# A change to a kernel

A Trainium2 kernel in Tile for eight cores. Each change is traced through the code before it is run; then its result is given, and at the end why.

## The inputs

From the reference program:

~~~python
kernel_name = 'mk_decoder_preln_d1_seqx_r4_683c66'
~~~

The reference program's inputs, by name, type and shape, before any split over the cores:

~~~text
x: bfloat16 [32, 128, 256]
ctx_1024: bfloat16 [32, 128, 256]
L0_attn_Wq: bfloat16 [256, 256]
L0_attn_bq: bfloat16 [256]
L0_attn_Wk: bfloat16 [256, 256]
L0_attn_bk: bfloat16 [256]
L0_attn_Wv: bfloat16 [256, 256]
L0_attn_bv: bfloat16 [256]
L0_attn_Wo: bfloat16 [256, 256]
L0_attn_bo: bfloat16 [256]
L0_xattn_Wq: bfloat16 [256, 256]
L0_xattn_Wk: bfloat16 [256, 256]
L0_xattn_Wv: bfloat16 [256, 256]
L0_ffn_w1_w: bfloat16 [1024, 256]
L0_ffn_w1_s: bfloat16 [1024]
L0_ffn_w2_w: bfloat16 [1024, 256]
L0_ffn_w2_s: bfloat16 [1024]
L0_ffn_h1_w: bfloat16 [1024, 1024]
L0_ffn_h1_s: bfloat16 [1024]
L0_ffn_h2_w: bfloat16 [1024, 1024]
L0_ffn_h2_s: bfloat16 [1024]
L0_ffn_w3_w: bfloat16 [256, 1024]
L0_ffn_w3_s: bfloat16 [256]
~~~

## The kernel

This version passes the check below. Parts that the changes do not touch are left out, as marked.

~~~python
from contextlib import ExitStack
from concourse import mybir
F32 = mybir.dt.float32
BF16 = mybir.dt.bfloat16
ACT = mybir.ActivationFunctionType
ALU = mybir.AluOpType
AX = mybir.AxisListType
ENG = mybir.EngineType
GROUPS = [list(range(8))]
EIGHT = ("core_a", "core_b", "hbm")
NB = 4
def input_shard_spec():
    rows = (EIGHT, None)
    vec = (EIGHT,)
    return {
# ... lines 16 to 19 left out
        "L0_ffn_h1_w": rows,
        "L0_ffn_h2_w": rows,
        "L0_ffn_w3_w": rows,
        "L0_ffn_w1_s": vec,
        "L0_ffn_w2_s": vec,
        "L0_ffn_h1_s": vec,
# ... lines 26 to 45 stand in the diff
        self.rels, self.slot, self.t = 0, None, None
# ... lines 47 to 138 stand in the diff
                    cost += 108
                rows = o.rows
# ... lines 141 to 172 stand in the diff
        for d in o.deps:
            if d.eng != o.eng:
                t = max(t, d.end + (0 if d.eng == "X" else 350 if d.eng == "WIRE" or o.eng == "WIRE" else 190))
            elif o.eng not in ("PE", "WIRE"):
                t = max(t, d.end + 125)
        return t
def kernel(tc, ins, outs):
# ... lines 180 to 183 left out
    def idle(slot, n):
        t = pp.tile([128, 512], F32, name="idle", tag=f"p{slot}", bufs=1)
        for _ in range(n):
            pe.matmul(t[:, 0:128], lhsT=zeros["w"][:], rhs=zeros["w"][:], start=True, stop=True)
    plan = Plan(idle)
    op = plan.op
    with ExitStack() as stack:
# ... lines 191 to 198 left out
        class Buf:
            def __init__(self, shape, dtype, name, bufs):
                self.args = (shape, dtype, name, bufs)
                self.t = None
            def __getitem__(self, k):
                if self.t is None:
                    shape, dtype, name, bufs = self.args
# ... lines 206 to 213 left out
        bias = single([128, 3, 256], BF16, "bias")
# ... lines 215 to 223 left out
        x_bf = single([128, NB, 256], BF16, "x_bf")
        ctx_bf = single([128, NB, 256], BF16, "ctx_bf")
        wnat, nat, came = {}, {}, {}
# ... lines 227 to 243 left out
        bo = single([128, 256], BF16, "bo")
# ... lines 245 to 251 left out
        bv = single([128, 256], BF16, "bv")
# ... lines 253 to 268 left out
        v1 = [single([128, 16, 17], BF16, f"v1_{b}") for b in range(NB)]
        v2 = [single([128, 16, 17], BF16, f"v2_{b}") for b in range(NB)]
        negm = [single([128, 4, 32], BF16, f"negm{i}") for i in range(2 * NB)]
        def mk_band():
# ... lines 273 to 275 left out
        def mk_par():
            dve.tensor_reduce(out=par[:], in_=band[:].rearrange("p j a d -> p a j d"), axis=AX.XY, op=ALU.add)
            dve.tensor_scalar(out=parq[:], in0=par[:], scalar1=0.25, scalar2=None, op0=ALU.mult)
        def mk_causal():
# ... lines 280 to 282 left out
        def mk_ones():
            for t in v1 + v2:
                pool.memset(t[:, :, 16:17], 1.0)
        def mk_sel(j):
            def f():
                if j == 0:
                    pool.memset(esel[:], 0.0)
                pool.affine_select(out=esel[:], in_=esel[:], compare_op=ALU.not_equal, fill=1.0,
                                   base=-32 * j, pattern=[[-1, 4], [0, 128]], channel_multiplier=1)
            return f
        def mk_negm():
# ... lines 294 to 325 stand in the diff
        h1a = single([128, 8, 8, 128], BF16, "h1_all")
        h2m = single([128, 8, 128], BF16, "h2_mine")
        h2a = single([128, 8, 8, 128], BF16, "h2_all")
        w3m = single([128, 8, 32], BF16, "w3_mine")
        w3a = single([128, 8, 8, 32], BF16, "w3_all")
        y = single([128, NB, 256], BF16, "y")
# ... lines 332 to 339 left out
        link, landed = {}, []
        def open_link():
            link["cc"] = stack.enter_context(
                tc.collective(replica_groups=GROUPS, shared_outs=[d for d, _ in shared], sems=len(shared)))
        def send(i):
            cc = link["cc"]
# ... lines 346 to 353 stand in the diff
                if extra is None:
# ... lines 355 to 366 stand in the diff
                        for kb in range(2):
                            c = (w * 2 + kb) * 128
# ... lines 369 to 392 stand in the diff
            rs = Buf([128, 1], F32, "rs", 4)
            xn = Buf([128, 256], BF16, "xn", 4)
            def stats():
                dve.bn_stats(out=st[:], in_=src)
            def aggr():
                dve.bn_aggr(out=mv[:], in_=st[:])
            def eps():
                dve.tensor_scalar(out=ve[:], in0=mv[:, 1:2], scalar1=1e-5, scalar2=None, op0=ALU.add)
            def rstd():
                pool.tensor_tensor(out=rs[:], in0=ve[:], in1=halfneg[:], op=ALU.pow)
# ... lines 403 to 421 stand in the diff
                          start=(kb == 0), stop=(kb == 1 and bi is None))
            if bi is not None:
                pe.matmul(ps[:, 0:256], lhsT=ones[:], rhs=bias[:, bi, :], start=False, stop=True)
        def chan_major(ps, col, xT, w, bi=None):
            for mb in range(2):
                dst = ps[:, col + mb * 128 : col + mb * 128 + 128]
                for kb in range(2):
                    pe.matmul(dst, lhsT=w(kb, mb), rhs=xT[:, kb, :],
                              start=(kb == 0), stop=(kb == 1 and bi is None))
                if bi is not None:
                    pe.matmul(dst, lhsT=bias[:, bi, mb * 128 : mb * 128 + 128], rhs=ones[:], start=False, stop=True)
        def plain(n):
# ... lines 434 to 441 stand in the diff
                chan_major(bk, 0, cT, plain("xattn_Wk"))
            def even():
                (dve.tensor_scalar_mul if ("kT", b) in ON_DVE else act.mul)(flat(kT[:, b, 0]), bk[:, 0:256], 0.25)
            def odd():
                if ("kT1", b) in ON_DVE:
                    dve.tensor_scalar(out=flat(kT[:, b, 1]), in0=bk[:, 0:256], scalar1=parq[:, 1:2], scalar2=None, op0=ALU.mult)
                else:
                    act.mul(out=flat(kT[:, b, 1]), in_=bk[:, 0:256], mul=parq[:, 1:2])
# ... lines 450 to 463 stand in the diff
                    if first:
                        psum(o)
                    for blk in range(2):
                        for pr in range(2):
                            h, c = blk * 8 + j * 2 + pr, (blk * 2 + pr) * 128
                            pe.matmul(o[:, h * 17 : h * 17 + 17], lhsT=pts[j][:, c : c + 128],
                                      rhs=v[:, h, :], start=True, stop=True)
# ... lines 471 to 484 stand in the diff
            qm = Buf([128, 2, 128], BF16, "qm", 3)
            def mqk():
                psum(q)
                chan_major(q, 0, xT, plain("attn_Wq"), 0)
                chan_major(q, 256, xT, plain("attn_Wk"), 1)
            def mv():
                psum(sv)
                tok_major(sv, xT, "attn_Wv", 2 if V_BIAS[b] == "e" else None)
            def vadd(eng, src):
                return lambda: eng.tensor_tensor(out=v1[b][:, :, 0:16], in0=heads(src()), in1=heads(bv[:]), op=ALU.add)
            def phi():
                dve.scalar_tensor_tensor(out=flat(qk[:]), in0=e[:], scalar=1.0, in1=q[:], op0=ALU.min, op1=ALU.max)
            def odd():
                if b in ODD_ACT:
# ... lines 499 to 520 stand in the diff
                    for p in range(2):
                        for j in range(4):
                            if blk == 0 and p == 0:
                                psum(sb[j])
                            g = slice(32 * j, 32 * j + (32 if p else 16))
                            c = (blk * 2 + p) * 128
# ... lines 527 to 537 stand in the diff
                return lambda: act.copy(out=flat(pts[j][:]), in_=sb[j][:])
            def on_sbuf(j):
                return lambda: dve.tensor_tensor(out=flat(pts[j][:]), in0=flat(pts[j][:]), in1=flat(causal[:]), op=ALU.mult)
            def on_pool(j):
                return lambda: pool.affine_select(out=pts[j][:], in_=pts[j][:], compare_op=ALU.is_ge, fill=0.0,
                                                  base=0, pattern=[[0, 4], [1, 128]], channel_multiplier=-1)
            done = {}
            for how in "pds":
                for j in range(4):
# ... lines 547 to 559 stand in the diff
                def __init__(self, p):
# ... lines 561 to 568 stand in the diff
            def floor():
                dve.tensor_scalar(out=den[:], in0=hv(o)[:, :, 16:17], scalar1=1e-6, scalar2=None, op0=ALU.add)
            def inv():
                dve.reciprocal(out=rec[:], in_=den[:])
# ... lines 573 to 605 stand in the diff
                    for p in range(2):
                        for j in range(4):
                            if blk == 0 and p == 0:
                                psum(sb[j])
                            g = slice(32 * j, 32 * j + (32 if p else 16))
# ... lines 611 to 623 stand in the diff
                    return lambda: dve.tensor_reduce(out=nm[:, j, 0:4], in_=sb[j][:].rearrange("p (s k) -> p s k", s=4),
                                                     axis=AX.X, op=ALU.max, negate=True)
                tb = Bank("mm", BF16)
                nmT = Buf([128, 128], BF16, "nmT", 3)
                def mt():
                    psum(tb)
                    pe.transpose(tb[:, 0:128], flat(nm[:]), ident[:])
                def scores():
# ... lines 632 to 638 left out
                def shift():
                    for s in range(4):
                        for j in js:
                            g = slice(32 * j, 32 * j + 32)
                            pe.matmul(ab[j][:, s * 128 : s * 128 + 128], lhsT=esel[g, s, :], rhs=nmT[g, :],
# ... lines 644 to 660 stand in the diff
                dve.reciprocal(out=rec[:], in_=hv(o)[:, :, 16:17])
            def norm():
                dve.tensor_tensor(out=heads(ao[:]), in0=hv(o)[:, :, 0:16],
                                  in1=rec[:].broadcast_to([128, 16, 16]), op=ALU.mult)
# ... lines 665 to 675 stand in the diff
            hB = single([128, 8, 128], BF16, f"hB{b}")
# ... lines 677 to 683 stand in the diff
                    psum(ps)
                    for i in range(2):
                        for w in range(2):
                            c = (w * 2 + i) * 128
                            for kb in range(2):
                                pe.matmul(ps[:, c : c + 128], lhsT=fa[:, m0 + i, w, kb, :], rhs=x3T[:, b, kb, :],
                                          start=(kb == 0), stop=(kb == 1))
                def half():
                    dve.scalar_tensor_tensor(out=flat(t[:]), in0=flat(g[:]), scalar=1.0, in1=ps[:, 0:256],
                                             op0=ALU.add, op1=ALU.mult)
                def gate():
                    dve.tensor_tensor(out=flat(hA[:, m0 : m0 + 2, :]), in0=ps[:, 256:512], in1=flat(t[:]), op=ALU.mult)
                def up():
# ... lines 697 to 711 stand in the diff
                    def mm(k0, ps=ps, m0=m0):
                        def fn():
                            if k0 == 0:
                                psum(ps)
                            for i in range(4):
                                for kb in (k0, k0 + 1):
                                    pe.matmul(ps[:, i * 128 : i * 128 + 128], lhsT=wa[:, m0 + i, kb, :], rhs=src[:, kb, :],
                                              start=(kb == 0 and i == 0), stop=(kb == 7 and i == 3))
                        return fn
                    def gelu(ps=ps, m0=m0):
# ... lines 722 to 734 stand in the diff
                    def fn():
                        if k0 == 0:
                            psum(ps)
                        for kb in range(k0, k1):
                            pe.matmul(ps[:, 0 : c1 - c0], lhsT=hC[:, kb, :], rhs=w3a[:, c0 // 32 : c1 // 32, kb, :],
                                      start=(kb == 0), stop=(kb == 7))
                    return fn
                def add(ps=ps, c0=c0, c1=c1):
                    dve.tensor_tensor(out=y[:, b, c0:c1], in0=ps[:, 0 : c1 - c0], in1=x2[:, b, c0:c1], op=ALU.add)
                def give(i=i, c0=c0, c1=c1):
                    send(4 + b + i)
# ... lines 746 to 756 stand in the diff
        prep("attn_Wo", "Wo")
        prep("xattn_Wk", "xWk")
        prep("xattn_Wv", "xWv")
        prep("xattn_Wq", "xWq")
# ... lines 761 to 763 left out
        for b in range(NB):
            kr, vr = ctx_side(b)
            x3.append(attn2(b, attn1(b), kr, vr))
# ... lines 767 to 771 stand in the diff
~~~

## The check

Each version is built for the chip and then run in the instruction-level simulator with its race detector on. The run must end, and the outputs must be finite and agree with the reference within bounds. A version can fail by a data race, a semaphore race, a deadlock, NaN or inf, wrong values, a read of memory that it has not written, or a refusal by the build. The simulator fills memory that was never written with NaN and refuses most reads of bytes that still belong to an earlier tile. Tile gives a tile its slot at its first write; tiles of one tag take their slots in the order in which the code first writes them, while other ready work may be reordered; a deadlock over slots is found when the kernel is built.

## Change 1, to the kernel above

~~~diff
--- before.py
+++ after.py
@@ -26,20 +26,42 @@
         "L0_ffn_h2_s": vec,
         "L0_ffn_w3_s": vec,
     }
-STAGGER = 12000
-SWITCH, ROWS = 3000, 0
-ORDER = {}
-for _n in ("ln1", "qk", "v1", "s1", "mask1", "pv1", "o1", "ln2", "q2", "l2", "max2", "st2", "exp2", "pv2", "ln3",
-           "ctxk", "ctxv", "silu", "h1", "h2", "w3", "fw"):
-    ORDER.update({(_n, _b): 0 for _b in range(NB)})
-ORDER.update({_n: 0 for _n in ("Wq", "Wk", "Wv", "Wo", "xWk", "xWv", "xWq")})
-ON_DVE = {"Wq"}
-MASKS = ["ddps"] * NB
-X2_POOL = set()
-GATE_POOL = set()
-V_BIAS = ["e"] * NB
-ODD_ACT = set()
-HALVES = set()
+ON_DVE = {
+    ("aT", 2), ("aT", 3), ("cT", 1), ("cT", 3), ("kT1", 0), ("nmT", 0), ("q2", 0), ("q2", 1), ("q2", 3), ("v1", 1),
+    ("v2", 1), ("x3T", 2), ("xT1", 0), ("xT1", 1), ("xT1", 2), ("xT2", 0), ("xT2", 3), "Wv",
+}
+MASKS = ["ddps", "dppp", "dppp", "dppp"]
+X2_POOL = {0}
+GATE_POOL = {(0, 0), (0, 2), (1, 0), (1, 2), (2, 0), (2, 2), (3, 0), (3, 2)}
+V_BIAS = ["e", "e", "e", "e"]
+ODD_ACT = {1, 2, 3}
+HALVES = {0}
+SEQUENCE = [
+    0, 2, 1, 9, 3, 52, 10, 53, 54, 133, 12, 55, 11, 134, 14, 135, 13, 56, 136, 211, 57, 58, 212, 59, 213, 289, 214,
+    137, 15, 282, 138, 60, 215, 63, 283, 8, 139, 18, 290, 61, 64, 140, 4, 19, 291, 62, 24, 216, 65, 25, 141, 217,
+    66, 144, 6, 69, 67, 45, 16, 71, 70, 68, 46, 72, 17, 82, 73, 142, 74, 75, 76, 292, 22, 77, 47, 143, 78, 5, 79,
+    23, 146, 49, 242, 80, 48, 147, 30, 81, 218, 7, 148, 154, 150, 83, 35, 149, 31, 152, 84, 151, 219, 85, 20, 153,
+    86, 32, 87, 145, 88, 220, 155, 156, 21, 157, 158, 126, 33, 89, 164, 26, 221, 127, 34, 287, 159, 27, 90, 160,
+    224, 161, 225, 288, 131, 28, 91, 230, 232, 162, 92, 226, 50, 231, 93, 228, 293, 227, 128, 132, 51, 94, 40, 129,
+    229, 95, 222, 130, 105, 294, 320, 223, 36, 104, 295, 233, 234, 37, 296, 97, 96, 235, 236, 297, 106, 38, 108,
+    237, 107, 100, 238, 29, 163, 109, 239, 98, 165, 110, 99, 298, 240, 101, 111, 300, 166, 102, 41, 241, 167, 103,
+    243, 168, 112, 299, 244, 113, 114, 115, 42, 169, 39, 302, 116, 301, 170, 204, 117, 303, 205, 284, 43, 171, 308,
+    118, 209, 310, 286, 172, 206, 309, 173, 119, 306, 174, 120, 121, 304, 175, 122, 207, 245, 176, 285, 307, 177,
+    123, 208, 311, 180, 305, 210, 124, 125, 179, 312, 360, 181, 365, 363, 178, 361, 313, 44, 314, 370, 366, 362,
+    368, 184, 367, 371, 364, 315, 182, 246, 374, 316, 183, 247, 317, 369, 185, 372, 375, 383, 248, 189, 373, 378,
+    186, 249, 318, 376, 188, 379, 377, 187, 380, 319, 250, 381, 251, 190, 191, 252, 382, 192, 193, 384, 194, 195,
+    385, 196, 386, 253, 197, 321, 387, 254, 198, 199, 255, 322, 393, 200, 256, 388, 323, 389, 324, 258, 390, 201,
+    391, 257, 202, 394, 392, 325, 259, 326, 395, 203, 260, 327, 403, 261, 417, 406, 404, 413, 418, 405, 396, 419,
+    414, 407, 408, 415, 397, 262, 416, 409, 263, 411, 421, 410, 265, 420, 328, 412, 426, 329, 330, 422, 331, 266,
+    423, 267, 424, 264, 427, 425, 332, 333, 268, 269, 270, 334, 271, 428, 336, 429, 272, 431, 335, 430, 432, 337,
+    433, 273, 338, 434, 274, 339, 340, 275, 435, 341, 276, 436, 277, 342, 278, 437, 438, 279, 280, 398, 281, 343,
+    346, 451, 344, 456, 454, 345, 446, 452, 399, 447, 453, 449, 460, 448, 457, 455, 400, 441, 461, 458, 450, 347,
+    348, 462, 349, 439, 350, 401, 351, 464, 440, 402, 463, 465, 352, 469, 353, 459, 470, 354, 355, 471, 356, 442,
+    357, 472, 443, 358, 466, 444, 473, 445, 467, 359, 499, 468, 503, 500, 489, 501, 504, 494, 502, 490, 505, 492,
+    479, 497, 506, 495, 480, 496, 481, 491, 482, 493, 474, 483, 498, 475, 512, 507, 508, 509, 510, 513, 511, 514,
+    515, 517, 516, 476, 477, 522, 478, 523, 524, 484, 485, 518, 486, 519, 487, 520, 488, 525, 521, 526, 527, 532,
+    533, 528, 534, 529, 535, 530, 536, 531,
+]
 class Bank:
     def __init__(self, kind, dtype=F32):
         self.kind, self.dtype = kind, dtype
@@ -47,92 +69,46 @@
     def __getitem__(self, k):
         return self.t[k]
 class Op:
-    def __init__(self, eng, cost, fn, deps, prio, acq, rel, table, rows):
-        self.eng, self.cost, self.fn, self.deps, self.prio = eng, cost, fn, deps, prio
+    def __init__(self, eng, cost, fn, deps, acq, rel, table, rows):
+        self.eng, self.cost, self.fn, self.deps = eng, cost, fn, deps
         self.acq, self.rel, self.table, self.rows = acq, rel, table, rows
-        self.end, self.due = None, 0
+        self.end = None
 class Plan:
     KINDS = {"mm": (0, 1, 2, 3), "f": (2, 3, 0, 1), "s": (4, 5, 6, 7)}
     def __init__(self, idle):
         self.ops = []
         self.idle = idle
-    def op(self, eng, cost, fn, deps=(), prio=0, acq=(), rel=(), table=None, rows=False):
-        o = Op(eng, cost, fn, [d for d in deps if d is not None], (prio, len(self.ops)), list(acq), list(rel), table, rows)
+    def op(self, eng, cost, fn, deps=(), acq=(), rel=(), table=None, rows=False):
+        o = Op(eng, cost, fn, [d for d in deps if d is not None], list(acq), list(rel), table, rows)
         for b in o.rel:
             b.rels += 1
         self.ops.append(o)
         return o
     def at(self, t):
-        o = Op("X", 0, None, [], (0, 0), [], [], None, False)
+        o = Op("X", 0, None, [], [], [], None, False)
         o.end = t
         return o
-    def order(self):
+    def order(self, sequence):
         free = {e: 0.0 for e in ("PE", "ACT", "DVE", "POOL", "WIRE")}
         slot_free = [0.0] * 8
         table, rows = "exp", False
         s_left = sum(1 for o in self.ops if any(b.kind == "s" for b in o.acq))
-        f_begun = False
         out = []
-        users = {}
-        for o in reversed(self.ops):
-            o.way = o.cost + 190 + max(getattr(o, "way", 0), o.due)
-            for d in o.deps:
-                d.way = max(getattr(d, "way", 0), o.way)
-        for o in self.ops:
-            o.prio = (o.prio[0] - o.way, o.prio[1])
-            o.missing = 0
-            for d in o.deps:
-                if d.eng != "X":
-                    o.missing += 1
-                    users.setdefault(id(d), []).append(o)
-        ready = [o for o in self.ops if o.missing == 0]
-        for o in ready:
-            o.after = self.after(o)
-        def slots_for(banks):
-            pick, t = [], 0.0
-            for b in banks:
-                allowed = list(self.KINDS[b.kind])
-                if b.kind == "f" and s_left == 0:
-                    allowed += self.KINDS["s"]
-                allowed = [i for i in allowed if i not in pick]
-                if not allowed:
-                    return None, None
-                i = min(allowed, key=lambda i: slot_free[i])
-                if slot_free[i] == float("inf"):
-                    return None, None
-                pick.append(i)
-                t = max(t, slot_free[i])
-            return pick, t
-        while ready:
-            best = {}
-            for o in ready:
-                t = max(free[o.eng], o.after)
-                pick = []
-                if o.acq:
-                    pick, tb = slots_for(o.acq)
-                    if pick is None:
-                        continue
-                    t = max(t, tb + 190)
-                best.setdefault(o.eng, []).append((t, o, pick))
-            choice = None
-            for e, cand in best.items():
-                t0 = min(c[0] for c in cand)
-                now = [c for c in cand if c[0] <= t0 + 60]
-                c = min(now, key=lambda c: self.rank(c[1], table, rows))
-                soon = [h for h in cand if h[1].prio < c[1].prio and t0 + 60 < h[0] < c[0] + c[1].cost - 60 and h[0] < t0 + 350]
-                if soon:
-                    h = min(soon, key=lambda h: self.rank(h[1], table, rows))
-                    c = min((x for x in now if x[0] + x[1].cost <= h[0] + 60), key=lambda x: self.rank(x[1], table, rows), default=h)
-                if choice is None or c[0] < choice[0]:
-                    choice = c
-            t, o, pick = choice
+        for i in sequence:
+            o = self.ops[i]
+            t, pick = max(free[o.eng], self.after(o)), []
+            for b in o.acq:
+                allowed = self.KINDS[b.kind] + (self.KINDS["s"] if b.kind == "f" and s_left == 0 else ())
+                pick.append(min((i for i in allowed if i not in pick), key=lambda i: slot_free[i]))
+                t = max(t, slot_free[pick[-1]] + 190)
+            assert t < float("inf"), "no bank"
             cost = o.cost
             if o.eng == "PE":
                 begun = max(free["PE"], 700)
                 n = int((t - begun - 50) / 107 if t < 5000 else (t - begun - 100) * 0.85 / 66)
                 unused = [i for i in range(8) if i not in pick and slot_free[i] <= begun]
                 if n > 0 and unused:
-                    out.append(Op("PE", 0, lambda n=n, i=unused[0]: self.idle(i, n), [], 0, [], [], None, False))
+                    out.append(lambda n=n, i=unused[0]: self.idle(i, n))
                 if t < 5000:
                     cost *= 1.62
                 if o.rows and not rows:
@@ -141,32 +117,19 @@
             if o.table and o.table != table:
                 cost += 1283
                 table = o.table
-            o.start = t
             o.end = t + cost
             free[o.eng] = o.end
             for b, i in zip(o.acq, pick):
                 b.slot, b.done = i, 0.0
                 slot_free[i] = float("inf")
-                f_begun = f_begun or b.kind == "f"
-            if any(b.kind == "s" for b in o.acq):
-                s_left -= 1
+            s_left -= any(b.kind == "s" for b in o.acq)
             for b in o.rel:
                 b.rels -= 1
                 b.done = max(b.done, o.end)
                 if b.rels == 0:
                     slot_free[b.slot] = b.done
-            ready.remove(o)
-            for u in users.get(id(o), ()):
-                u.missing -= 1
-                if u.missing == 0:
-                    u.after = self.after(u)
-                    ready.append(u)
-            out.append(o)
+            out.append(o.fn)
         return out
-    @staticmethod
-    def rank(o, table, rows):
-        late = SWITCH if o.table and o.table != table else ROWS if o.rows and not rows else 0
-        return o.prio[0] + late, o.prio[1]
     @staticmethod
     def after(o):
         t = 0.0
@@ -294,32 +257,32 @@
             for b in range(NB):
                 for t in negm[2 * b : 2 * b + (2 if b in HALVES else 1)]:
                     pool.memset(t[:], 0.0)
-        c_band = op("POOL", 1057, mk_band, prio=0)
-        c_par = op("DVE", 399, mk_par, [c_band], prio=0)
-        c_causal = op("POOL", 1165, mk_causal, prio=0)
-        c_ones = op("POOL", 568, mk_ones, [c_causal], prio=0)
-        c_sel = [op("POOL", 579 if j else 1165, mk_sel(j), [plan.at(7000)], prio=0) for j in range(4)]
-        c_negm = op("POOL", 540 + 135 * len(HALVES), mk_negm, [plan.at(7000)], prio=0)
+        c_band = op("POOL", 1057, mk_band)
+        c_par = op("DVE", 399, mk_par, [c_band])
+        c_causal = op("POOL", 1165, mk_causal)
+        c_ones = op("POOL", 568, mk_ones, [c_causal])
+        c_sel = [op("POOL", 1165, mk_sel(0), [plan.at(7000)])]
+        c_sel += [op("POOL", 579, mk_sel(j), c_sel[:]) for j in range(1, 4)]
+        c_negm = op("POOL", 540 + 135 * len(HALVES), mk_negm, [plan.at(7000)])
         wT, wready = {}, {}
-        def evac(key, prio, n, dst, src, deps, rel, half=False):
+        def evac(key, n, dst, src, deps, rel, half=False):
             if key in ON_DVE:
                 cost = (n / 1.92 if half else n / 0.96) + 66
-                return op("DVE", cost, lambda: dve.tensor_copy(out=dst(), in_=src()), deps, prio, rel=rel)
-            return op("ACT", n / 1.2 + 51, lambda: act.copy(out=dst(), in_=src()), deps, prio, rel=rel)
+                return op("DVE", cost, lambda: dve.tensor_copy(out=dst(), in_=src()), deps, rel=rel)
+            return op("ACT", n / 1.2 + 51, lambda: act.copy(out=dst(), in_=src()), deps, rel=rel)
         def flat(t):
             return t.rearrange("p a b -> p (a b)")
         def prep(n, key):
             wT[n] = single([128, 2, 256], BF16, n + "T")
             b = Bank("mm", BF16)
-            prio = ORDER[key]
             def mm():
                 psum(b)
                 for kb in range(2):
                     for mb in range(2):
                         c = kb * 256 + mb * 128
                         pe.transpose(b[:, c : c + 128], wnat[n][:, mb, kb * 128 : kb * 128 + 128], ident[:])
-            t = op("PE", 264, mm, [came[n]], prio, acq=[b])
-            wready[n] = evac(key, prio, 512, lambda: flat(wT[n][:]), lambda: b[:, 0:512], [t], [b], True)
+            t = op("PE", 264, mm, [came[n]], acq=[b])
+            wready[n] = evac(key, 512, lambda: flat(wT[n][:]), lambda: b[:, 0:512], [t], [b], True)
         fm = single([128, 2, 2, 128], BF16, "w12_mine")
         fa = single([128, 8, 2, 2, 128], BF16, "w12_all")
         h1m = single([128, 8, 128], BF16, "h1_mine")
@@ -346,8 +309,8 @@
             d, s = shared[i]
             inc = cc.remote_dma_broadcast_einops(d, s, remote_sem=cc.sems[i], repeat="R p f -> S p R f")
             cc.wait_inc(cc.sems[i], inc, acquire=[d])
-        c_link = op("POOL", 200, open_link, prio=0)
-        def scaled(n, prio, extra=None):
+        c_link = op("POOL", 200, open_link)
+        def scaled(n, extra=None):
             t, s = nat[n]
             o = single(list(t.shape), BF16, n + "sc")
             def f():
@@ -355,12 +318,11 @@
                     dve.tensor_scalar(out=o[:], in0=t[:], scalar1=s[:], scalar2=None, op0=ALU.mult)
                 else:
                     dve.tensor_scalar(out=o[:], in0=t[:], scalar1=s[:], scalar2=extra, op0=ALU.mult, op1=ALU.mult)
-            return o, op("DVE", 129 + t.shape[1] * 0.261, f, [came[n]], prio)
+            return o, op("DVE", 129 + t.shape[1] * 0.261, f, [came[n]])
         def ffn_weight(i):
             b = Bank("mm", BF16)
-            prio = ORDER["fw", i]
             if i == 0:
-                srcs = [scaled("w1", prio, 0.5), scaled("w2", prio)]
+                srcs = [scaled("w1", 0.5), scaled("w2")]
                 def mm():
                     psum(b)
                     for w, (o, _) in enumerate(srcs):
@@ -369,24 +331,24 @@
                             pe.transpose(b[:, c : c + 128], o[:, kb * 128 : kb * 128 + 128], ident[:])
                 cols, dst = 512, shared[0][1]
             else:
-                srcs = [scaled(("h1", "h2", "w3")[i - 1], prio)]
+                srcs = [scaled(("h1", "h2", "w3")[i - 1])]
                 p = 32 if i == 3 else 128
                 cols, dst = 8 * p, shared[i][1]
                 def mm():
                     psum(b)
                     for kb in range(8):
                         pe.transpose(b[:, kb * p : kb * p + p], srcs[0][0][:, kb * 128 : kb * 128 + 128], ident[0:p, 0:p])
-            t = op("PE", 260 if i == 0 else 500, mm, [o for _, o in srcs], prio, acq=[b])
-            e = evac(("fw", i), prio, cols, lambda: dst, lambda: b[:, 0:cols], [t], [b], True)
-            g = op("POOL", 100, lambda: send(i), [e, c_link], prio)
-            landed.append(op("WIRE", cols * 5.69, lambda: None, [g], prio))
+            t = op("PE", 260 if i == 0 else 500, mm, [o for _, o in srcs], acq=[b])
+            e = evac(("fw", i), cols, lambda: dst, lambda: b[:, 0:cols], [t], [b], True)
+            g = op("POOL", 100, lambda: send(i), [e, c_link])
+            landed.append(op("WIRE", cols * 5.69, lambda: None, [g]))
         x1 = single([128, NB, 256], F32, "x1")
         x2 = single([128, NB, 256], F32, "x2")
         kT = single([128, NB, 2, 2, 128], BF16, "kT")
         x3T = single([128, NB, 2, 128], BF16, "x3T")
         def heads(t):
             return t.rearrange("p (h d) -> p h d", h=16)
-        def layernorm(src, deps, prio, cost=323):
+        def layernorm(src, deps, cost=323):
             st = Buf([128, 6], F32, "st", 4)
             mv = Buf([128, 2], F32, "mv", 4)
             ve = Buf([128, 1], F32, "ve", 4)
@@ -403,19 +365,19 @@
             def norm():
                 dve.tensor_scalar(out=xn[:], in0=src, scalar1=mv[:, 0:1], scalar2=rs[:],
                                   op0=ALU.subtract, op1=ALU.mult)
-            a = op("DVE", 335, stats, deps, prio)
-            a = op("DVE", 75, aggr, [a], prio)
-            a = op("DVE", 70, eps, [a], prio)
-            r = op("POOL", 505, rstd, [a], prio - 60)
-            return xn, op("DVE", cost, norm, [r], prio)
-        def flip(src, ready, dst, prio, key):
+            a = op("DVE", 335, stats, deps)
+            a = op("DVE", 75, aggr, [a])
+            a = op("DVE", 70, eps, [a])
+            r = op("POOL", 505, rstd, [a])
+            return xn, op("DVE", cost, norm, [r])
+        def flip(src, ready, dst, key):
             b = Bank("mm", BF16)
             def mm():
                 psum(b)
                 for kb in range(2):
                     pe.transpose(b[:, kb * 128 : kb * 128 + 128], src[:, kb * 128 : kb * 128 + 128], ident[:])
-            t = op("PE", 130, mm, ready, prio, acq=[b])
-            return evac(key, prio, 256, dst, lambda: b[:, 0:256], [t], [b], True)
+            t = op("PE", 130, mm, ready, acq=[b])
+            return evac(key, 256, dst, lambda: b[:, 0:256], [t], [b], True)
         def tok_major(ps, xT, w, bi=None):
             for kb in range(2):
                 pe.matmul(ps[:, 0:256], lhsT=xT[:, kb, :], rhs=wT[w][:, kb, :],
@@ -434,8 +396,7 @@
             return lambda kb, mb: wT[n][:, kb, mb * 128 : mb * 128 + 128]
         def ctx_side(b):
             cT = Buf([128, 2, 128], BF16, "cT", 3)
-            pk, pw = ORDER["ctxk", b], ORDER["ctxv", b]
-            f = flip(ctx_bf[:, b, :], [came["ctx"]], lambda: flat(cT[:]), min(pk, pw), ("cT", b))
+            f = flip(ctx_bf[:, b, :], [came["ctx"]], lambda: flat(cT[:]), ("cT", b))
             bk, bv = Bank("mm"), Bank("mm")
             def mk():
                 psum(bk)
@@ -450,14 +411,15 @@
             def mv():
                 psum(bv)
                 tok_major(bv, cT, "xattn_Wv")
-            t = op("PE", 264, mk, [f, wready["xattn_Wk"]], pk, acq=[bk])
-            k = [op("DVE", 335, even, [t], pk, rel=[bk]) if ("kT", b) in ON_DVE else op("ACT", 264, even, [t], pk, rel=[bk]),
-                 op("DVE", 394, odd, [t, c_par], pk, rel=[bk]) if ("kT1", b) in ON_DVE
-                 else op("ACT", 357, odd, [t, c_par], pk, rel=[bk])]
-            t = op("PE", 264, mv, [f, wready["xattn_Wv"]], pw, acq=[bv])
-            v = evac(("v2", b), pw, 256, lambda: v2[b][:, :, 0:16], lambda: heads(bv[:, 0:256]), [t, c_ones], [bv])
+            t = op("PE", 264, mk, [f, wready["xattn_Wk"]], acq=[bk])
+            k = [op("DVE", 335, even, [t], rel=[bk]) if ("kT", b) in ON_DVE
+                 else op("ACT", 264, even, [t], rel=[bk]),
+                 op("DVE", 394, odd, [t, c_par], rel=[bk]) if ("kT1", b) in ON_DVE
+                 else op("ACT", 357, odd, [t, c_par], rel=[bk])]
+            t = op("PE", 264, mv, [f, wready["xattn_Wv"]], acq=[bv])
+            v = evac(("v2", b), 256, lambda: v2[b][:, :, 0:16], lambda: heads(bv[:, 0:256]), [t, c_ones], [bv])
             return k, v
-        def pv(pts, ready, extra, v, prio):
+        def pv(pts, ready, extra, v):
             o = Bank("mm")
             def mm(j, first):
                 def fn():
@@ -471,14 +433,14 @@
                 return fn
             ts = []
             for i, j in enumerate(ready):
-                ts.append(op("PE", 86, mm(j, i == 0), [ready[j], extra] + ts[-1:], prio, acq=[o] if i == 0 else ()))
+                ts.append(op("PE", 86, mm(j, i == 0), [ready[j], extra] + ts[-1:], acq=[o] if i == 0 else ()))
             return o, ts[-1]
         def hv(o):
             return o[:, 0:272].rearrange("p (h e) -> p h e", e=17)
         def attn1(b):
-            xn, r = layernorm(x_bf[:, b, :], [came["x"]], ORDER["ln1", b], 256)
+            xn, r = layernorm(x_bf[:, b, :], [came["x"]], 256)
             xT = Buf([128, 2, 128], BF16, "xT", 4)
-            f = flip(xn, [r], lambda: flat(xT[:]), ORDER["ln1", b], ("xT1", b))
+            f = flip(xn, [r], lambda: flat(xT[:]), ("xT1", b))
             q, sv = Bank("mm"), Bank("mm")
             e = Buf([128, 512], BF16, "e", 2)
             qk = Buf([128, 4, 128], BF16, "qk", 3)
@@ -499,22 +461,21 @@
                     act.mul(out=qm[:], in_=qk[:, 0:2, :], mul=par[:, 1:2])
                 else:
                     dve.tensor_scalar(out=qm[:], in0=qk[:, 0:2, :], scalar1=par[:, 1:2], scalar2=None, op0=ALU.mult)
-            prio = ORDER["qk", b]
-            t = op("PE", 792, mqk, [f, wready["attn_Wq"], wready["attn_Wk"], came["bias"]], prio, acq=[q])
+            t = op("PE", 792, mqk, [f, wready["attn_Wq"], wready["attn_Wk"], came["bias"]], acq=[q])
             x = op("ACT", 571, lambda: act.activation(out=e[:], in_=q[:], func=ACT.Exp, bias=minus[:]),
-                   [t], prio, table="exp")
-            ph = op("DVE", 602, phi, [x], prio, rel=[q])
-            ph = op("ACT", 400, odd, [ph, c_par], prio) if b in ODD_ACT else op("DVE", 196, odd, [ph, c_par], prio)
-            pw = ORDER["v1", b]
-            t = op("PE", 393 if V_BIAS[b] == "e" else 264, mv, [f, wready["attn_Wv"]], pw, acq=[sv])
+                   [t], table="exp")
+            ph = op("DVE", 602, phi, [x], rel=[q])
+            ph = (op("ACT", 400, odd, [ph, c_par]) if b in ODD_ACT
+                  else op("DVE", 196, odd, [ph, c_par]))
+            t = op("PE", 393 if V_BIAS[b] == "e" else 264, mv, [f, wready["attn_Wv"]], acq=[sv])
             if V_BIAS[b] == "e":
-                vr = evac(("v1", b), pw, 256, lambda: v1[b][:, :, 0:16], lambda: heads(sv[:, 0:256]), [t, c_ones], [sv])
+                vr = evac(("v1", b), 256, lambda: v1[b][:, :, 0:16], lambda: heads(sv[:, 0:256]), [t, c_ones], [sv])
             elif V_BIAS[b] == "v":
-                vr = op("DVE", 335, vadd(dve, lambda: sv[:, 0:256]), [t, c_ones, came["bo"]], pw, rel=[sv])
+                vr = op("DVE", 335, vadd(dve, lambda: sv[:, 0:256]), [t, c_ones, came["bo"]], rel=[sv])
             else:
                 vb = Buf([128, 256], BF16, "vb", 2)
-                vr = evac(("v1", b), pw, 256, lambda: vb[:], lambda: sv[:, 0:256], [t], [sv])
-                vr = op("POOL", 623, vadd(pool, lambda: vb[:]), [vr, c_ones, came["bo"]], pw)
+                vr = evac(("v1", b), 256, lambda: vb[:], lambda: sv[:, 0:256], [t], [sv])
+                vr = op("POOL", 623, vadd(pool, lambda: vb[:]), [vr, c_ones, came["bo"]])
             sb = [Bank("s") for j in range(4)]
             def ms(blk):
                 def fn():
@@ -527,11 +488,9 @@
                             pe.matmul(sb[j][:, c : c + 128], lhsT=qk[g, 2 + blk, :],
                                       rhs=qm[g, blk, :] if p else qk[g, blk, :], start=True, stop=True)
                 return fn
-            prio = ORDER["s1", b]
-            t = op("PE", 132, ms(0), [ph], prio, acq=sb, rows=True)
-            t = op("PE", 132, ms(1), [t], prio, rows=True)
+            t = op("PE", 132, ms(0), [ph], acq=sb, rows=True)
+            t = op("PE", 132, ms(1), [t], rows=True)
             pts = [Buf([128, 4, 128], BF16, "pt", 12) for j in range(4)]
-            prio = ORDER["mask1", b]
             def on_dve(j):
                 return lambda: dve.tensor_tensor(out=flat(pts[j][:]), in0=sb[j][:], in1=flat(causal[:]), op=ALU.mult)
             def on_act(j):
@@ -547,13 +506,13 @@
                     if MASKS[b][j] != how:
                         continue
                     if how == "d":
-                        done[j] = op("DVE", 602, on_dve(j), [t, c_causal], prio, rel=[sb[j]])
+                        done[j] = op("DVE", 602, on_dve(j), [t, c_causal], rel=[sb[j]])
                         continue
-                    c = op("ACT", 478, on_act(j), [t], prio, rel=[sb[j]])
+                    c = op("ACT", 478, on_act(j), [t], rel=[sb[j]])
                     if how == "p":
-                        done[j] = op("POOL", 579, on_pool(j), [c], prio - 55)
+                        done[j] = op("POOL", 579, on_pool(j), [c])
                     else:
-                        done[j] = op("DVE", 335, on_sbuf(j), [c, c_causal], prio)
+                        done[j] = op("DVE", 335, on_sbuf(j), [c, c_causal])
             ranks = sorted(range(4), key=lambda j: "dps".index(MASKS[b][j]))
             done = {j: done[j] for j in ranks}
             class Flat:
@@ -561,8 +520,7 @@
                     self.p = p
                 def __getitem__(self, k):
                     return flat(self.p[:])[k]
-            prio = ORDER["pv1", b]
-            o, t = pv([Flat(p) for p in pts], done, vr, v1[b], prio)
+            o, t = pv([Flat(p) for p in pts], done, vr, v1[b])
             den = Buf([128, 16, 1], F32, "den", 2)
             rec = Buf([128, 16, 1], F32, "rec", 2)
             ao = Buf([128, 256], BF16, "ao", 3)
@@ -573,33 +531,31 @@
             def norm():
                 dve.tensor_tensor(out=heads(ao[:]), in0=hv(o)[:, :, 0:16],
                                   in1=rec[:].broadcast_to([128, 16, 16]), op=ALU.mult)
-            n = op("DVE", 81, floor, [t], prio)
-            n = op("DVE", 169, inv, [n], prio)
-            n = op("DVE", 335, norm, [n], prio, rel=[o])
+            n = op("DVE", 81, floor, [t])
+            n = op("DVE", 169, inv, [n])
+            n = op("DVE", 335, norm, [n], rel=[o])
             aT = Buf([128, 2, 128], BF16, "aT", 3)
-            prio = ORDER["o1", b]
-            f = flip(ao, [n], lambda: flat(aT[:]), prio, ("aT", b))
+            f = flip(ao, [n], lambda: flat(aT[:]), ("aT", b))
             w = Bank("mm")
             def mo():
                 psum(w)
                 tok_major(w, aT, "attn_Wo")
             xr = op("POOL", 623, lambda: pool.tensor_tensor(out=x1[:, b, :], in0=x_bf[:, b, :], in1=bo[:], op=ALU.add),
-                    [r, came["bo"]], ORDER["ln1", b] + 5)
-            t = op("PE", 264, mo, [f, wready["attn_Wo"]], prio, acq=[w])
+                    [r, came["bo"]])
+            t = op("PE", 264, mo, [f, wready["attn_Wo"]], acq=[w])
             return op("DVE", 335, lambda: dve.tensor_tensor(out=x1[:, b, :], in0=w[:, 0:256], in1=x1[:, b, :], op=ALU.add),
-                      [t, xr], prio, rel=[w])
+                      [t, xr], rel=[w])
         def attn2(b, ready, kr, vr):
-            xn, r = layernorm(x1[:, b, :], [ready], ORDER["ln2", b])
+            xn, r = layernorm(x1[:, b, :], [ready])
             xT = Buf([128, 2, 128], BF16, "xT", 4)
-            f = flip(xn, [r], lambda: flat(xT[:]), ORDER["ln2", b], ("xT2", b))
+            f = flip(xn, [r], lambda: flat(xT[:]), ("xT2", b))
             qb = Bank("mm")
             q = Buf([128, 2, 128], BF16, "q2", 3)
             def mq():
                 psum(qb)
                 chan_major(qb, 0, xT, plain("xattn_Wq"))
-            prio = ORDER["q2", b]
-            t = op("PE", 264, mq, [f, wready["xattn_Wq"]], prio, acq=[qb])
-            qr = evac(("q2", b), prio, 256, lambda: flat(q[:]), lambda: qb[:, 0:256], [t], [qb])
+            t = op("PE", 264, mq, [f, wready["xattn_Wq"]], acq=[qb])
+            qr = evac(("q2", b), 256, lambda: flat(q[:]), lambda: qb[:, 0:256], [t], [qb])
             sb = [Bank("s") for j in range(4)]
             def ml(blk):
                 def fn():
@@ -611,13 +567,11 @@
                             c = (blk * 2 + p) * 128
                             pe.matmul(sb[j][:, c : c + 128], lhsT=q[g, blk, :], rhs=kT[g, b, p, blk, :], start=True, stop=True)
                 return fn
-            prio = ORDER["l2", b]
-            t = op("PE", 132, ml(0), [qr] + kr, prio, acq=sb, rows=True)
-            t = op("PE", 132, ml(1), [t], prio, rows=True)
+            t = op("PE", 132, ml(0), [qr] + kr, acq=sb, rows=True)
+            t = op("PE", 132, ml(1), [t], rows=True)
             parts = [(0, 1), (2, 3)] if b in HALVES else [(0, 1, 2, 3)]
             ab = [Bank("s") for j in range(4)]
             pts = [Buf([128, 512], BF16, "pt2", 12) for j in range(4)]
-            prio = ORDER["max2", b]
             def cross(js, nm):
                 rows = slice(32 * js[0], 32 * js[-1] + 32)
                 def mx(j):
@@ -644,17 +598,16 @@
                                       start=False, stop=(s == 3))
                 def ex(j):
                     return lambda: act.activation(out=pts[j][:], in_=ab[j][:], func=ACT.Exp)
-                m = [op("DVE", 598, mx(j), [t, c_negm], ORDER["max2", b], rel=[sb[j]]) for j in js]
-                u = op("PE", 66, mt, m, ORDER["max2", b], acq=[tb])
-                nr = evac(("nmT", b), ORDER["max2", b], 128, lambda: nmT[rows, :], lambda: tb[rows, 0:128], [u], [tb], True)
-                u = op("PE", 264 if len(js) == 4 else 200, scores, m, ORDER["st2", b], acq=[ab[j] for j in js], rows=True)
-                u = op("PE", 264 if len(js) == 4 else 172, shift, [u, nr] + c_sel, ORDER["st2", b], rows=True)
-                return {j: op("ACT", 478, ex(j), [u], ORDER["exp2", b], rel=[ab[j]], table="exp") for j in js}
+                m = [op("DVE", 598, mx(j), [t, c_negm], rel=[sb[j]]) for j in js]
+                u = op("PE", 66, mt, m, acq=[tb])
+                nr = evac(("nmT", b), 128, lambda: nmT[rows, :], lambda: tb[rows, 0:128], [u], [tb], True)
+                u = op("PE", 264 if len(js) == 4 else 200, scores, m, acq=[ab[j] for j in js], rows=True)
+                u = op("PE", 264 if len(js) == 4 else 172, shift, [u, nr] + c_sel, rows=True)
+                return {j: op("ACT", 478, ex(j), [u], rel=[ab[j]], table="exp") for j in js}
             done = {}
             for i, js in enumerate(parts):
                 done.update(cross(js, negm[b * 2 + i]))
-            prio = ORDER["pv2", b]
-            o, t = pv(pts, done, vr, v2[b], prio)
+            o, t = pv(pts, done, vr, v2[b])
             rec = Buf([128, 16, 1], F32, "rec", 2)
             ao = Buf([128, 256], F32, "ao2", 2)
             def inv():
@@ -665,11 +618,12 @@
             def add():
                 eng = pool if b in X2_POOL else dve
                 eng.tensor_tensor(out=x2[:, b, :], in0=ao[:], in1=x1[:, b, :], op=ALU.add)
-            n = op("DVE", 165, inv, [t], prio)
-            n = op("DVE", 335, norm, [n], prio, rel=[o])
-            n = op("POOL", 650, add, [n], prio - 60) if b in X2_POOL else op("DVE", 335, add, [n], prio)
-            xn, r = layernorm(x2[:, b, :], [n], ORDER["ln3", b])
-            return flip(xn, [r], lambda: flat(x3T[:, b]), ORDER["ln3", b], ("x3T", b))
+            n = op("DVE", 165, inv, [t])
+            n = op("DVE", 335, norm, [n], rel=[o])
+            n = (op("POOL", 650, add, [n]) if b in X2_POOL
+                 else op("DVE", 335, add, [n]))
+            xn, r = layernorm(x2[:, b, :], [n])
+            return flip(xn, [r], lambda: flat(x3T[:, b]), ("x3T", b))
         outv = out.rearrange("(r b) s d -> b s r d", r=8)
         def ffn(b, ready):
             hA = single([128, 8, 128], BF16, f"hA{b}")
@@ -677,7 +631,6 @@
             hC = hA
             def silu(m0):
                 ps = Bank("f")
-                prio = ORDER["silu", b]
                 g = Buf([128, 2, 128], F32, "g", 3)
                 t = Buf([128, 2, 128], F32, "t", 3)
                 def mm():
@@ -697,15 +650,15 @@
                     act.copy(out=flat(u[:]), in_=ps[:, 256:512])
                 def gate_pool():
                     pool.tensor_tensor(out=flat(hA[:, m0 : m0 + 2, :]), in0=flat(u[:]), in1=flat(t[:]), op=ALU.mult)
-                a = op("PE", 528, mm, [ready, landed[0]], prio, acq=[ps])
-                h = op("ACT", 264, lambda: act.activation(out=flat(g[:]), in_=ps[:, 0:256], func=ACT.Tanh), [a], prio)
-                h = op("DVE", 335, half, [h], prio, rel=[ps])
+                a = op("PE", 528, mm, [ready, landed[0]], acq=[ps])
+                h = op("ACT", 264, lambda: act.activation(out=flat(g[:]), in_=ps[:, 0:256], func=ACT.Tanh), [a])
+                h = op("DVE", 335, half, [h], rel=[ps])
                 if (b, m0) in GATE_POOL:
                     u = Buf([128, 2, 128], F32, "u", 3)
-                    c = op("ACT", 264, up, [a], prio, rel=[ps])
-                    return op("POOL", 650, gate_pool, [h, c], prio - 50)
-                return op("DVE", 335, gate, [h], prio, rel=[ps])
-            def layer(wa, src, deps, dst, prio, there):
+                    c = op("ACT", 264, up, [a], rel=[ps])
+                    return op("POOL", 650, gate_pool, [h, c])
+                return op("DVE", 335, gate, [h], rel=[ps])
+            def layer(wa, src, deps, dst, there):
                 done = []
                 for m0 in (0, 4):
                     ps = Bank("f")
@@ -722,13 +675,12 @@
                         act.activation(out=flat(dst[:, m0 : m0 + 4, :]), in_=ps[:], func=ACT.Gelu)
                     t = None
                     for i in range(4):
-                        t = op("PE", 528, mm(2 * i), [t, deps[i], there], prio, acq=[ps] if i == 0 else ())
-                    done.append(op("ACT", 478, gelu, [t], prio, rel=[ps], table="gelu"))
+                        t = op("PE", 528, mm(2 * i), [t, deps[i], there], acq=[ps] if i == 0 else ())
+                    done.append(op("ACT", 478, gelu, [t], rel=[ps], table="gelu"))
                 return [done[0], done[0], done[1], done[1]]
             d = [silu(m0) for m0 in range(0, 8, 2)]
-            d = layer(h1a, hA, d, hB, ORDER["h1", b], landed[1])
-            d = layer(h2a, hB, d, hC, ORDER["h2", b], landed[2])
-            prio = ORDER["w3", b]
+            d = layer(h1a, hA, d, hB, landed[1])
+            d = layer(h2a, hB, d, hC, landed[2])
             for i, (c0, c1) in enumerate([(0, 128), (128, 256)] if b == NB - 1 else [(0, 256)]):
                 ps = Bank("f")
                 def mm(k0, k1, ps=ps, c0=c0, c1=c1):
@@ -746,11 +698,11 @@
                     if c1 == 256:
                         sp.dma_start(out=outv[b], in_=every[b][:])
                 n = c1 - c0
-                t = op("PE", n * 2.06, mm(0, 4), [d[0], landed[3]], prio, acq=[ps])
-                t = op("PE", n * 2.06, mm(4, 8), [t, d[2]], prio)
-                t = op("DVE", 66 + n / 0.96, add, [t], prio, rel=[ps])
-                g = op("POOL", 100, give, [t], prio)
-                op("WIRE", n * 5.69, lambda: None, [g], prio).due = (NB - 1 - b) * STAGGER
+                t = op("PE", n * 2.06, mm(0, 4), [d[0], landed[3]], acq=[ps])
+                t = op("PE", n * 2.06, mm(4, 8), [t, d[2]])
+                t = op("DVE", 66 + n / 0.96, add, [t], rel=[ps])
+                g = op("POOL", 100, give, [t])
+                op("WIRE", n * 5.69, lambda: None, [g])
         prep("attn_Wq", "Wq")
         prep("attn_Wk", "Wk")
         prep("attn_Wv", "Wv")
@@ -767,5 +719,5 @@
         for b in range(NB):
             ffn(b, x3[b])
         with tc.manual_schedule(engines={ENG.PE, ENG.Activation, ENG.DVE, ENG.Pool}):
-            for o in plan.order():
-                o.fn()
+            for issue in plan.order(SEQUENCE):
+                issue()
~~~

### Trace

1. The diff, hunk by hunk.
- Globals: `ORDER`, `STAGGER`, `SWITCH` and `ROWS` go. `ON_DVE`, `MASKS`, `X2_POOL`, `GATE_POOL`, `ODD_ACT` and `HALVES` get tuned values. `SEQUENCE` lists op numbers.
- `Op` and `Plan`: priorities go; `order` walks the list, choosing PSUM slots p0..p7 by `slot_free`, and returns callables.
- Constants: `c_sel[1..3]` now depend on `c_sel[0]`; `c_negm` covers one extra tile.
- `prep`, `scaled`, `ffn_weight`, `layernorm`, `flip`, `ctx_side`, `pv`, `attn1`, `attn2`, `ffn`: only the `prio` arguments go. Buffers, shapes and deps stay.
- Tail: `.due` goes; the loop calls `issue()`.

2. Op numbers decide everything. `plan.at` appends nothing. c_band 0, c_par 1, c_causal 2, c_ones 3, c_sel 4..7, c_negm 8, c_link 9. Seven `prep` calls give 10..23. `ffn_weight` gives 6+5+5+5 = 21 ops; its calls fall in unseen lines, but placing them at 24..44 makes the rest agree. Batch 0 is 45..125 (7 ctx, 33 attn1, 41 attn2 with two halves). Batches 1 to 3 have 78 each: 126..203, 204..281, 282..359. One ffn is 18 (two pool gates of 5, two plain of 4) + 10 + 10 + 5 = 43: 360..402, 403..445, 446..488. The last has 48: 489..536. The largest entry is 536, so the numbering fits.

3. Can `after` meet `d.end` of None? A sample: 52, 53, 54, 55, 56, 57, 58, 59, 60 appear in rising order. Batch 0 first half: 96 and 97, then 100 (scores), 98 (transpose), 99 (evacuation), 101 (shift). `scores` needs only `m`, so 100 ahead of 98 is legal. Layer h1 of the last batch issues 512 before 507; each group's own chain stays in order and both groups need the silu results 493, 498, 502 and 506. Those precede their users: 498 precedes 513, for instance. Nothing breaks here.

4. `c_sel += [op(..., c_sel[:]) for j in range(1, 4)]`: the slice is taken before the extension, so each depends on op 4 alone. The list has 4, then 6, then 5, then 7. Op 4 does the memset of `esel`; the other selects fill different diagonals in place, so their order commutes. Closed by `base=-32 * j`.

5. New operands. `ODD_ACT` runs `act.mul(out=qm[:], in_=qk[:, 0:2, :], mul=par[:, 1:2])`, a per-partition scale, which ScalarE accepts. `GATE_POOL` first copies `ps[:, 256:512]` to `u` on ACT; Pool reads `u` and `t`, both SBUF. `X2_POOL` reads `ao` and `x1`, SBUF. The Trainium skill's PSUM page bars GpSimd from PSUM, and none of these reads it. `ps` gets two releases, from 491 and 492, counted by `b.rels += 1`.

6. `HALVES = {0}`: do halves read unwritten bytes? `nm=negm[0]` and `negm[1]` are both cleared, because `mk_negm` takes `2 * b + 2` for b in HALVES. The transpose reads all of `nm`; rows 0:64 or 64:128 of `nmT` are written and only those rows `g` are read. Closed.

7. Slots over tags. `cT` has 3 bufs: first writes are 283, 46, 127, then 205. Readers of batch 0's tile, 47 and 50, precede 205, so one slot is already free. Were the slot of 283 wanted instead, its readers 284 and 287 are PE ops that need nothing from ACT op 205, so no cycle forms between the two. `e` (2 bufs) goes 60, 61, 141, 142, 218, 219. `g` (3) goes 500, 504, 501, 490, 505, 495: the fourth writer comes after the first reader. No cycle found.

8. Now the output end. The last batch's w3 loop makes, for i=0 (c0=0, c1=128): PE 527, PE 528, DVE 529, POOL 530, WIRE 531; for i=1 (c0=128, c1=256): PE 532, PE 533, DVE 534, POOL 535, WIRE 536. The list ends `527, 532, 533, 528, 534, 529, 535, 530, 536, 531`. So `give` of the second half (535) is issued before `give` of the first (530).

9. Does that order matter? `give` is `send(4 + b + i)` followed directly by `if c1 == 256: sp.dma_start(out=outv[b], in_=every[b][:])`. For 535: `send(8)`, then the DMA of the whole of `every[3]`. For 530: `send(7)`, no DMA. The output DMA is therefore written into the program before the broadcast and `cc.wait_inc(cc.sems[7], inc, acquire=[d])` that deliver columns 0:128. It can take a dependence on sems[8] only. In the old version equal priorities fell back on index within Pool's ready ops, with half 0 built first.

10. Could something else order them? Op 535's deps are `[t]`, its own add 534; no dep names 530. `order` checks only `deps`. Later code cannot issue a second copy: only c1 == 256 triggers one. Even if Tile holds this core's `send(7)` back behind its own DMA as a later write, the seven peers' writes into this core's `every[3]` hang on their own queues, not on this core's SP DMA. The Trainium skill's DMA page says that only the completion semaphore orders a DMA against an earlier one, and the wait for semaphore 7 stands after the read.

11. What shows first? The read of columns 0:128 and the remote writes of them are unordered on every schedule. By time, `send(7)` follows `send(8)` on Pool closely, so the bytes may well have landed when SP reads; then values look right and only the race detector objects. If `send(7)` is held back, the read meets bytes never written. The layout of `shared` and `every` is in lines left out, though `every[b][:]` feeding `outv[b]` covers both halves.

12. Weighing. Numbering, PSUM slots, operands and tag slots close. The swapped pair 535, 530 is the one fault found, present on every schedule: the final output DMA precedes the receipt of half its source. The forecast is a data race between that DMA and the incoming broadcast, with an unwritten read as the next likeliest form.

Verdict before the run: it fails with a data race (chance of passing: 24 in 100).

### Result

The version read memory that it had not written, or went out of bounds.

~~~text
concourse.bass_interp.WorkerFailure: Worker process crashed during simulation: 1 (exit code 1), 2 (exit code 1), 3 (exit code 1), 5 (exit code 1), 7 (exit code 1), 8 (exit code 1)
Worker 1 raised RuntimeError: Attempt to read data for sbuf tensor every3_199 (id: 64) accessed memory that's partially uninitialized
(The other workers' errors are in this exception's `raised`, and on stderr.)
~~~

## Trying a fix

Steps 8 to 10 found it. `every3_199` is `every[3]`: op 535 traces `send(8)` and the output DMA before op 530 traces `send(7)`, whose `acquire` covers the other half. The read is therefore partially uninitialized, and issuing 530 before 535 restores the wait.

~~~diff
--- before.py
+++ after.py
@@ -61,5 +61,5 @@
     479, 497, 506, 495, 480, 496, 481, 491, 482, 493, 474, 483, 498, 475, 512, 507, 508, 509, 510, 513, 511, 514,
     515, 517, 516, 476, 477, 522, 478, 523, 524, 484, 485, 518, 486, 519, 487, 520, 488, 525, 521, 526, 527, 532,
-    533, 528, 534, 529, 535, 530, 536, 531,
+    533, 528, 534, 529, 530, 535, 531, 536,
 ]
 class Bank:
~~~

With 530 before 535, both broadcasts and their declared counts precede the output DMA, which then waits for both halves. Op 530 still follows its add 529, and 535 follows 534. No tile, bank or byte is added. The earlier batches have one half each, so the slip cannot occur there. The remaining risk is a second ordering fault that this read hid, in a kernel partly left out; a pass is likely. Chance of passing: 90 in 100.

The patched version passed the check.

The run confirms that issuing 530 before 535 clears the unwritten read and leaves no fault that the check finds; the patched version was not run on a chip. This cures the fault: the DMA again waits for both halves. `shared` is left out, but the pass bears out that slot 7 covers the other half, as only the place of `send(7)` changed for the read. Swapping 531 and 536 was not needed, since both run `lambda: None`. Only the list's chosen order of 535 and 530 is given up.

## Why change 1 failed

The deciding rule is a settled fact about the tools: by default `wait_inc` executes nothing, and later accesses to the acquired buffer wait for its count. A DMA traced earlier is not held by it.

Before the change no dependence protected these lines either: with equal priorities, `rank` fell back on the lower index among ops that could start together, so the first half's chain went ahead. The list removed that tie-break.

A chip would be harmed too: nothing makes the DMA wait for the first half, so stale bytes can go out (not run on a chip).

The trace in hindsight. Steps 8 to 10 reached the cause; the wrong turn is in ranking its symptom. Step 11 says "the bytes may well have landed when SP reads; then values look right and only the race detector objects", and step 12 puts the race first. No timing was worked out. All eight cores run the same list, so every sender issues `send(8)` before `send(7)`, and the read is released by slot 8 alone; the first half is likely the later to land.

Step 10 sets aside a hold on `send(7)` because "the seven peers' writes into this core's `every[3]` hang on their own queues". Yet the peers run the same code: a hold behind the local DMA would delay every sender alike, making the unwritten read more likely. Whether Tile holds it is not shown.

The check fills never-written memory with NaN, and `every[3]` has no earlier writer in the printed lines, so a too-early read there can show as an unwritten read. Step 7 misreads two of its strings, without harm to its conclusion: in batch 2 op 218 is the `mqk` matmul, and the writer and reader of `e` are 219 and 220; for `g` the list has 501 before 504, so the order is 500, 501, 504, 490, 505, 495.

To carry over. When a change fixes issue order by a list of op numbers, check that every `wait_inc` whose bytes a read needs is issued before that read, whether the read is a DMA or a compute instruction. If all cores run that list, the read comes first and the buffer has no earlier writer, weigh an unwritten read above a race report.
